# A change to a kernel

A Trainium2 kernel in raw Bass. Each change is traced through the code before it is run; then its result is given, and at the end why.

## The inputs

From the reference program:

~~~python
kernel_name = 'mk_metaformer_d1_conv_nhwc1024_r4_d81d26'
~~~

The reference program's inputs, by name, type and shape:

~~~text
x: float32 [1, 64, 32, 256]
L0_conv_pairs: float32 [1, 32, 32, 32]
L0_conv_ln_m_g: float32 [64]
L0_conv_ln_m_b: float32 [64]
L0_conv_ln_p_g: float32 [32]
L0_conv_ln_p_b: float32 [32]
L0_conv_Wq: float32 [64, 64]
L0_conv_Wk: float32 [64, 64]
L0_conv_Wv: float32 [64, 64]
L0_conv_Wg: float32 [64, 64]
L0_conv_bg: float32 [64]
L0_conv_Wb: float32 [32, 8]
L0_conv_Wo: float32 [64, 64]
L0_conv_bo: float32 [64]
L0_ffn_router_w: float32 [256, 8]
L0_ffn_router_b: float32 [8]
L0_ffn_gate_w: float32 [8, 256, 512]
L0_ffn_gate_b: float32 [8, 512]
L0_ffn_up_w: float32 [8, 256, 512]
L0_ffn_up_b: float32 [8, 512]
L0_ffn_down_w: float32 [8, 512, 256]
L0_ffn_down_b: float32 [8, 256]
~~~

## The kernel

This version passes the check below. Parts that the changes do not touch are left out, as marked.

~~~python
import concourse.bass as bass
from concourse import mybir
from contextlib import ExitStack
D_MODEL = 64
N_SEQ = 32
L_COL = 256
HEADS = 8
D_HEAD = D_MODEL // HEADS
P_DIM = 32
EXPERTS = 8
FF = 512
P = 128
N_HALF = N_SEQ // 2
QUADS = N_HALF // 4
L_HALF = L_COL // 2
GROUP = 4
CHUNK = 16
PAIR = 2 * CHUNK
PAIRS = L_COL // PAIR
TOK = CHUNK * N_SEQ
VCOL = D_HEAD + 1
Q_SCALE = float(D_HEAD) ** -0.5
TOKENS = D_MODEL * N_SEQ
# ... lines 24 to 30 stand in the diff
W_PIECE = W_EXP // 3
ASSIGN = TILES * TOP_K
PIECES = 4
PIECE = ASSIGN // PIECES
GATE_BANK = (0, 1, 2, 5, 6, 0, 1, 2)
ROW = L_COL + EXPERTS
EPS_COL = 1e-6
EPS_TOK = 1e-5
def build(nc, x, pairs, ln_m_g, ln_m_b, ln_p_g, ln_p_b, Wq, Wk, Wv, Wg, bg, Wb, Wo, bo,
          router_w, router_b, gate_w, gate_b, up_w, up_b, down_w, down_b, out):
    fp32, fp16, i32 = mybir.dt.float32, mybir.dt.float16, mybir.dt.int32
    ALU, ACT, AX = mybir.AluOpType, mybir.ActivationFunctionType, mybir.AxisListType
    ctx = ExitStack()
    with ctx:
# ... lines 45 to 48 left out
        x_rows = sb("x_rows", [P, N_HALF, L_COL])
        z_stack = sb("z_stack", [P, L_COL, N_SEQ], fp16)
# ... lines 51 to 53 left out
        z_two = sb("z_two", [P, 2, PAIR * N_SEQ], fp16)
# ... lines 55 to 63 left out
        q_hi, q_lo, k_hi, k_lo = (z_two[:, i, TOK * k:TOK * (k + 1)] for i in range(2) for k in range(2))
# ... lines 65 to 83 left out
        before = k_lo[:, 384:512]
        banks = ctx.enter_context(nc.psum_tensor("bank", [P, 8, 512], fp32))
        bank = [banks[:, i, :] for i in range(8)]
        order = (0, 2, 1, 3)
# ... lines 88 to 93 left out
        z_pair = [z_two[:, i, :] for i in range(2)]
# ... lines 95 to 102 left out
        x_col.append([t[:, L_COL * n:L_COL * (n + 1)] for t in (gate[:, 0, :], att_t) for n in range(2)])
# ... lines 104 to 138 left out
        gate_b_all = x_rows[:].rearrange("p n l -> p (n l)")
        up_b_all = v_flat[:, 0:EXPERTS * FF]
        down_b_all = et_flat
        x_t = [[half[:, TOK * k:TOK * k + TOK] for k in range(4)] for half in (qe_words, se_flat)]
        ws_flat = w_stage[:].rearrange("p k w -> p (k w)")
        def two(flat, at, size, dt=None, parts=None):
            out2 = []
            for i in range(2):
                t = flat[:, at + size * i:at + size * (i + 1)]
                t = t.bitcast(dt) if dt else t
                out2.append(t.rearrange("p (c t) -> p c t", c=parts) if parts else t)
            return out2
        xg = [ws_flat[:, ROW * i:ROW * (i + 1)] for i in range(4)]
        x_hi = two(ve_flat, 0, P, fp16, 2)
# ... lines 153 to 158 stand in the diff
        u_sum = [proj, att]
        t_hi, t_lo = ([qe_words[:, 512 * i + 256 * k:512 * i + 256 * (k + 1)].bitcast(fp16)
                       .rearrange("p (c t) -> p c t", c=4) for i in range(2)] for k in range(2))
        h_hi, h_lo = ([qe_words[:, 1024 + 512 * i + 256 * k:1024 + 512 * i + 256 * (k + 1)].bitcast(fp16)
                       for i in range(2)] for k in range(2))
        r_place = se_flat.bitcast(fp16).rearrange("p (c t a) -> p c t a", c=PIECES, a=PIECE)
        r_values = gate[:].rearrange("p a b -> p (a b)")[:, 400:].bitcast(fp16).rearrange("p (t a) -> p t a", a=ASSIGN)
        r_dense, r_share = (ws_flat[:, 2048 + 128 * i:2048 + 128 * (i + 1)].rearrange("p (n e) -> p n e", n=TILES)
                            for i in range(2))
        r_iota128 = att_t[:, 0:128].bitcast(i32)
        iota_f = att_t[:, 128:256]
        r_b, r_p = (att_t[:, 400 + 16 * i:416 + 16 * i].bitcast(fp16) for i in range(2))
        tid_h = att_t[:, 432:440].bitcast(fp16)
        r_number = ws_flat[:, 1024:2048].bitcast(i32).rearrange("p (t a) -> p t a", a=PIECE)
        r_count = ws_flat[:, 2304:2816].bitcast(fp16).rearrange("p (t a) -> p t a", a=PIECE)
# ... lines 174 to 179 left out
        pad_rows = att_t[:, 336:336 + BLOCKS]
# ... lines 181 to 201 left out
        t_gather, t_scatter, t_expert = (ga_flat[:, 64 * i:64 * i + BLOCKS].bitcast(i32) for i in range(3))
        t_landed = [ga_flat[:, 256 + 64 * i:256 + 64 * i + BLOCKS].bitcast(i32) for i in range(2)]
        t_weight = ga_flat[:, 192:192 + BLOCKS]
# ... lines 205 to 207 left out
                ins.then_inc(signal, 1)
                count[0] += 1
                eng.wait_ge(signal, count[0])
                return count[0]
            return step
        names = """
            const_p const_v z_in0 z_in1 dve_step x_in0 x_in1 x_in2 x_in3 par_in pairs_in pair_par_in r_in
            w_in0 w_in1 w_in2 w_prep ones_ready pair_v pool_pair root_out table_loaded
            stats_ready mean_ready negm_ready xcol_dve xcol_act cen_ready sq_ready sum_ready pair_stats
            ztok_ready zhi_ready zlo_pool zlo_dve ztr_ready zst_act zst_dve
            pe_prep pe_bias vec_copied bias_high bias_copied
            q_ps k_ps v_ps g_ps s_ps av_ps at_ps wo_ps
            q_ready k_ready max_ready sub_ready exp_ready et_ready v_copied v_in
# ... lines 221 to 227 stand in the diff
        token_rows = nc.dram_tensor("token_rows", (TOKENS, ROW), fp32, kind="Internal").ap()
        r_view = token_rows.rearrange("(d h n) l -> h d n l", h=2, n=N_HALF)
        block = ctx.enter_context(nc.Block())
        x_view = x[0].rearrange("d (h n) l -> h d n l", h=2)
        @block.sync
        def _(sp):
            for q in range(QUADS):
                for h in range(2):
                    sp.dma_start(x_rows[64 * h:64 * h + 64, 4 * q:4 * q + 4, :],
                                 x_view[h, :, 4 * q:4 * q + 4, :]).then_inc(s[f"x_in{q}"], 16)
            for h in range(2):
                rows = slice(64 * h, 64 * h + 64)
                for k, w in enumerate((Wq, Wk, Wv, Wg)):
                    sp.dma_start(w_raw[rows, 64 * k:64 * k + 64], w).then_inc(s["par_in"], 16)
# ... lines 242 to 286 left out
            sp.dma_start(gate_rows, gate_b).then_inc(s["rows_in"], 16)
            o_view = out[0:TOKENS, :].rearrange("(d h n) l -> h d n l", h=2, n=N_HALF)
            up_rows = up_b.rearrange("e i -> (e i)")
            for part in range(2):
                if part == 1:
                    sp.wait_ge(s["av_ps"], 2 * PAIRS)
                    for k in range(2):
                        half = slice(EXPERTS * FF // 2 * k, EXPERTS * FF // 2 * (k + 1))
                        sp.dma_start(up_b_all[:, half], up_rows[half].partition_broadcast(P)).then_inc(s["up_rows"], 16)
# ... lines 296 to 300 left out
            sp.dma_start(down_b_all, down_b.rearrange("e l -> (e l)").partition_broadcast(P)).then_inc(s["bias_rows"], 16)
            for part in range(2):
# ... lines 303 to 308 left out
                for h in range(2):
                    sp.dma_start(r_view[h, :, tiles, 0:L_COL], xn[64 * h:64 * h + 64, tiles, :])\
                        .then_inc(s["rows_out"], 16)
            sp.wait_ge(s["w_ready"], 4)
            for h in range(2):
                sp.dma_start(r_view[h, :, :, L_COL:ROW], r_dense[64 * h:64 * h + 64, :, :]).then_inc(s["dense_out"], 16)
# ... lines 315 to 324 left out
            for i in range(2):
                sp.wait_ge(s[f"y_landed{i}"], 16 + 16 * ((BLOCKS + 1 - i) // 2))
        @block.gpsimd
        def _(pool):
# ... lines 329 to 370 left out
            def gate_plus_one(j):
                pool.wait_ge(s["gate_ready"], j + 1)
                pool.tensor_scalar(gate[:, j % 2, :], gate[:, j % 2, :], 1.0, None, ALU.add).then_inc(s["gate_one"], 1)
            def weights_low(e, pieces):
                for k in pieces:
                    pool.wait_ge(s["w_hi_done"], 2 * e + k + 1)
                    hi = w_exp[:, bass.ds(e * 2 * W_EXP + k * W_PIECE, W_PIECE)]
                    lo = w_exp[:, bass.ds(e * 2 * W_EXP + W_EXP + k * W_PIECE, W_PIECE)]
                    pool.tensor_tensor(lo, w_stage[:, k, :], hi, ALU.subtract).then_inc(s["w_lo_done"], 1)
            def weights_split(e):
                k = 2
                pool.wait_ge(s[f"w_in{k}"], 16 * (e + 1))
                pool.tensor_copy(w_exp[:, bass.ds(e * 2 * W_EXP + k * W_PIECE, W_PIECE)], w_stage[:, k, :])\
                    .then_inc(s["w_hi_pool"], 1)
                pool.wait_ge(s["w_hi_pool"], e + 1)
                hi = w_exp[:, bass.ds(e * 2 * W_EXP + k * W_PIECE, W_PIECE)]
                lo = w_exp[:, bass.ds(e * 2 * W_EXP + W_EXP + k * W_PIECE, W_PIECE)]
# ... lines 388 to 391 left out
                weights_low(j, [0])
                if j + 1 < PAIRS:
                    gate_plus_one(j + 1)
                weights_low(j, [1])
                weights_split(j)
            for j in range(PAIRS):
                pool_step(j)
            n_r = [0]
            def table(ins):
                ins.then_inc(s["route_p"], 1)
                n_r[0] += 1
                pool.wait_ge(s["route_p"], n_r[0])
            pool.wait_ge(s["w_lo_done"], 3 * EXPERTS)
            table(pool.iota(r_number, pattern=[[1, P], [0, PIECE]], base=0, channel_multiplier=0))
# ... lines 406 to 414 stand in the diff
            table(pool.iota(r_iota128, pattern=[[1, P]], base=0, channel_multiplier=0))
            table(pool.iota(r_thr, pattern=[[P, TILES]], base=0, channel_multiplier=0))
            for h in range(2):
                table(pool.iota(r_tid[64 * h:64 * h + 64, :], pattern=[[1, TILES]], base=1 + N_HALF * h,
                                channel_multiplier=N_SEQ))
            table(pool.iota(r_rev, pattern=[[-1, EXPERTS]], base=EXPERTS, channel_multiplier=0))
            table(pool.memset(r_keep, 1.0))
# ... lines 422 to 427 stand in the diff
                                   ALU.subtract, ALU.mult).then_inc(s["xn_pool"], 1)
            pool.wait_ge(s["prob_ready"], 1)
            pool.tensor_scalar(r_den, r_exp, 1.0, None, ALU.add).then_inc(s["den_ready"], 1)
            weight = steps(pool, s["w_ready"])
            pool.wait_ge(s["wfirst_ready"], 1)
            weight(pool.tensor_tensor(r_w[:, TILES:2 * TILES], r_exp, r_w[:, 0:TILES], ALU.mult))
            by_token = [P, TILES, EXPERTS]
            weight(pool.tensor_tensor(r_dense, r_top[:, 0], r_w[:, 0:TILES].unsqueeze(2).broadcast_to(by_token),
                                      ALU.mult))
            weight(pool.tensor_tensor(r_share, r_top[:, 1], r_w[:, TILES:2 * TILES].unsqueeze(2)
                                      .broadcast_to(by_token), ALU.mult))
            weight(pool.tensor_tensor(r_dense, r_dense, r_share, ALU.add))
            pool.wait_ge(s["rows_out"], 64)
            pool.wait_ge(s["dense_out"], 32)
# ... lines 442 to 447 stand in the diff
                    pool.wait_ge(s["share_ready"], b - 3)
                pool.indirect_dma_start(xg[b % 4], None, token_rows,
                                        bass.IndirectOffsetOnAxis(t_gather[:, b:b + 1], 0))\
                    .then_inc(s[f"x_got{b % 4}"], 16)
            def scatter(b):
                landed = [pool.value_load(t_landed[i][0:1, b:b + 1], min_val=16, max_val=8 * BLOCKS + 24)
                          for i in range(2)] if b >= 1 else []
# ... lines 455 to 461 stand in the diff
            for b in range(BLOCKS):
                if b + 6 < BLOCKS:
                    gather(b + 6)
                if b == 0:
                    pool.wait_ge(s["landed_ready"], 2)
                scatter(b)
        @block.tensor
        def _(pe):
            def keep_warm(count, free_bank=bank[7]):
                for _ in range(count):
                    pe.matmul(free_bank[:], ident_h[:], ones_h[:].unsqueeze(1).broadcast_to([P, 4, P]),
                              start=True, stop=True)
            def fold_vectors():
                pe.wait_ge(s["par_in"], 16 * N_PAR)
# ... lines 476 to 480 left out
                for c in range(2):
                    mm = pe.matmul(bank[7][:, 8:16], minus_mean, rw_sb[:, c, :], start=(c == 0), stop=(c == 1))
                mm.then_inc(s["pe_prep"], 1)
            def pair_bias():
                pe.wait_ge(s["pair_v"], 2)
                for i in range(N_SEQ):
                    rows = slice(32 * (i // 8), 32 * (i // 8) + 32)
                    out_v = bank[6][rows, 0:64].rearrange("p (h i) -> p h i", i=8)
                    mm = pe.matmul(out_v[:, :, i % 8], pr[1][rows, i % 8, :], wb_sb[rows, :], start=True, stop=True)
                mm.then_inc(s["pe_bias"], 1)
            def centre(k):
# ... lines 492 to 500 left out
                for i in range(4):
                    mm = pe.matmul(bank[k][:, P * i:P * i + P], x_col[q][i][:, L_HALF * h:L_HALF * h + L_HALF],
                                   center, start=True, stop=True)
                mm.then_inc(s["cen_ready"], 1)
            def stack_tokens(k):
# ... lines 506 to 513 left out
                for t in range(8):
                    mm = pe.transpose(dst[:, P * t:P * t + P], z_parts[k][:, t, :, :].rearrange("p s d -> p (s d)"),
                                      ident_h[:])
                mm.then_inc(s["ztr_ready"], 1)
# ... lines 518 to 532 left out
            def project(j, z, first=False):
# ... lines 534 to 540 left out
                for k, ready in ((0, "q_ps"), (1, "k_ps")):
                    for w, st in ((w_hi, True), (w_lo, False)):
                        for c in range(2):
                            mm = pe.matmul(bank[k if first else 4 + k][64 * c:64 * c + 64, :],
                                           w[:, 64 * k:64 * k + 64],
                                           z[:, TOK * c:TOK * c + TOK], start=st, stop=not st)
                    mm.then_inc(s[ready], 1)
            def values(j, z):
                pe.wait_ge(s["q_ready"], j + 1)
                for t in range(8):
                    for w, st in ((w_hi, True), (w_lo, False)):
                        mm = pe.matmul(bank[4][:, D_MODEL * t:D_MODEL * t + D_MODEL],
                                       z[:, P * t:P * t + P], w[:, 128:192], start=st, stop=not st)
                mm.then_inc(s["v_ps"], 1)
            def gates(j, z):
                pe.wait_ge(s["k_ready"], GROUP * (j + 1))
                for w, st in ((w_hi, True), (w_lo, False)):
                    for c in range(2):
                        mm = pe.matmul(bank[5][64 * c:64 * c + 64, :], w[:, 192:256],
                                       z[:, TOK * c:TOK * c + TOK]
                                       .rearrange("p (q u n) -> p u q n", q=4, u=4), start=st, stop=not st)
                mm.then_inc(s["g_ps"], 1)
            def scores(j, par, first=False):
# ... lines 564 to 573 left out
                for q in range(4):
                    for u in range(4):
                        i = 4 * q + u
                        for c in range(2):
                            for g in range(2):
                                r0 = 64 * c + 32 * g
                                mm = pe.matmul(bank[2 * c + g][32 * u:32 * u + 32, P * q:P * q + P],
# ... lines 581 to 583 left out
                mm.then_inc(s["s_ps"], 1)
            def attend(j, c, par, first=False):
# ... lines 586 to 591 left out
                for h in range(HEADS):
                    for q in range(4):
                        mm = pe.matmul(av[32 * q:32 * q + 32, :, h, :],
                                       e_t[:, c, h // 4, P * q + 32 * (h % 4):P * q + 32 * (h % 4) + 32],
                                       v_tile[par][:, :, 4 * c + q, h, :], start=True, stop=True)
                mm.then_inc(s["av_ps"], 1)
            def turn_result(j):
                pe.wait_ge(s["norm_ready"], 2 * (j + 1))
                pe.wait_ge(s["x1_ready"], 1 + j)
                for u in range(4):
                    mm = pe.transpose(bank[7][:, P * u:P * u + P], att_n[:, u, :, :].rearrange("p c v -> p (c v)"),
                                      ident[:])
                mm.then_inc(s["at_ps"], 1)
            def project_out(j):
                pe.wait_ge(s["gated_ready"], j + 1)
                turned = att_t[:].rearrange("p (u q h n) -> p h q u n", u=4, q=4, h=2)
                for c in range(2):
                    for h in range(2):
                        mm = pe.matmul(bank[7][64 * h:64 * h + 64, 256 * c:256 * c + 256], wo_half2[:, c, :],
                                       turned[:, h], start=True, stop=True)
                mm.then_inc(s["wo_ps"], 1)
# ... lines 613 to 639 left out
            def router_tokens(c, k):
                if c == 1:
                    pe.wait_ge(s["rt_sb"], k + 1)
                for t in range(4):
                    mm = pe.transpose(bank[k][:, P * t:P * t + P], x_rows[:, 4 * k + t, P * c:P * c + P], ident[:])
                mm.then_inc(s["rt_ps"], 1)
            def router_logits(c, k):
                pe.wait_ge(s["rt_sb"], 4 * c + k + 1)
                mm = pe.matmul(bank[4][32 * k:32 * k + 32, :], rw_pad[:, c, :], x_t[c][k], start=(c == 0),
                               stop=(c == 1), skip_group_check=True)
                if c == 1 and k == 3:
                    mm.then_inc(s["logit_ps"], 1)
# ... lines 652 to 679 left out
            for k in range(4):
                mm = pe.transpose(bank[6][:, P * k:P * k + P], logit_t[:, P * k:P * k + P], ident[:])
            mm.then_inc(s["lt_ps"], 1)
            def gate_bias_rows(experts):
                for e in experts:
                    if e >= 5:
                        pe.wait_ge(s["gb_ready"], e - 4)
                    pe.matmul(bank[GATE_BANK[e]], ident[0:EXPERTS, e:e + 1].broadcast_to([EXPERTS, P]), gate_rows,
                              start=True, stop=True).then_inc(s["gb_ps"], 1)
            pe.wait_ge(s["rows_in"], 16)
# ... lines 690 to 696 left out
            pe.wait_ge(s["values_ready"], 1)
            for a in range(ASSIGN):
                if a % PIECE == 0:
                    pe.wait_ge(s["place_ready"], a // PIECE + 1)
                mm = pe.matmul(bank[4][:, 0:BLOCKS], r_place[:, a // PIECE, :, a % PIECE], r_values[:, :, a], start=(a == 0),
                               stop=(a == ASSIGN - 1))
            mm.then_inc(s["tab_ps"], 1)
            gate_bias_rows(range(6, EXPERTS))
            keep_warm(4)
            GU = [[bank[0], bank[1]], [bank[2], bank[3]]]
            XT, HT, YB = bank[4], bank[5], bank[6]
            expert_reg = [pe.alloc_register(f"pe_expert{i}") for i in range(4)]
            def load_expert(b, at):
                pe.reg_load(expert_reg[at], t_expert[0:1, bass.ds(b, 1)])
            def weights_of(at):
                return pe.snap(expert_reg[at], min_val=0, max_val=EXPERTS - 1) * (2 * W_EXP)
            def tokens_in(four, k, first=False):
# ... lines 714 to 717 left out
                for c in range(2):
                    mm = pe.transpose(XT[:, P * c:P * c + P], xg[k][:, P * c:P * c + P], ident[:])
                mm.then_inc(s["xt_ps"], 1)
            def hidden(b, par, k, e, first=False):
                if k == 0:
                    pe.wait_ge(s["xl_ready"], b + 1)
                if not first:
                    pe.wait_ge(s["gadd_ready"] if k == 0 else s["uadd_ready"], b - 1)
                n = 0
                for xs, w in ((x_hi, 0), (x_hi, 1), (x_lo, 0)):
                    for c in range(2):
                        mm = pe.matmul(GU[par][k][:], xs[par][:, c, :],
                                       w_exp[:, w * W_EXP + k * W_PIECE + c * FF:][:, bass.ds(e, FF)],
                                       start=(n == 0), stop=(n == 5))
                        n += 1
                mm.then_inc(s["gu_ps"], 1)
            def down(turn, par, e, first=False, last=False):
                b = 2 * turn + par
                if last:
# ... lines 737 to 744 stand in the diff
                        if last:
                            pe.wait_ge(s["hl_ready"], b + 1)
# ... lines 747 to 753 stand in the diff
                mm.then_inc(s["y_ps"], 1)
            def pe_block(turn, k, four, first=False, more=True):
                n, par = 2 * turn + k % 2, k % 2
                e1 = weights_of(k)
                hidden(n, par, 0, e1)
                if more:
                    tokens_in(four + k // 3, (k + 1) % 4)
                    load_expert(n + 1, (k + 1) % 4)
                hidden(n, par, 1, e1)
                down(turn - 1, par, weights_of((k + 2) % 4), first=first)
            pe.wait_ge(s["tables_ready"], 1)
            for b in range(3):
                load_expert(b, b)
            tokens_in(0, 0, first=True)
            keep_warm(4)
            pe.wait_ge(s["gb_ready"], EXPERTS)
# ... lines 770 to 788 left out
            for c in range(4):
                mm = pe.transpose(HT[:, P * c:P * c + P], h_sb[0][:, P * c:P * c + P], ident[:])
            mm.then_inc(s["ht_ps"], 1)
            down(BLOCKS // 2 - 1, 1, weights_of(1))
            down(BLOCKS // 2, 0, weights_of(2), last=True)
        @block.scalar
        def _(act):
# ... lines 796 to 809 left out
            for n in (4, 5, 6, 7, 14, 15):
                act.activation(x_col[n // 4][n % 4], x_rows[:, n, :], ACT.Identity, bias=neg_mean[:, n:n + 1],
                               scale=rs_col[:, n:n + 1]).then_inc(s["xcol_act"], 1)
            def squared(k):
# ... lines 814 to 816 left out
                act.activation(squares[k % QUADS], bank[k], ACT.Square, scale=1.0 / 8).then_inc(s["sq_ready"], 1)
# ... lines 818 to 820 left out
            def high_parts(k):
                act.wait_ge(s["ztok_ready"], k + 1)
                act.activation(z_parts[k][:, :, 0, :], z_tok[k].rearrange("p (t d) -> p t d", t=8),
                               ACT.Copy).then_inc(s["zhi_ready"], 1)
            def stack_out(k):
                h, q = stages[k]
                act.wait_ge(s["ztr_ready"], k + 1)
                act.activation(z_stack_v[:, h, :, :, 4 * q:4 * q + 4],
                               stacked[k].bitcast(fp16).rearrange("p (i h l) -> p l h i", i=4, h=2),
                               ACT.Copy).then_inc(s["zst_act"], 1)
            def bias_high():
                act.wait_ge(s["pe_bias"], 1)
                bias_v = bias_t[0:32, :].rearrange("p (h i) -> p h i", i=N_SEQ)
                for i in range(4):
                    rows, cols = slice(32 * i, 32 * i + 32), slice(8 * i, 8 * i + 8)
                    act.activation(bias_v[:, :, cols], bank[6][rows, 0:64].rearrange("p (h i) -> p h i", i=8),
                                   ACT.Copy).then_inc(s["bias_high"], 1)
# ... lines 838 to 847 left out
            def values_out(j):
# ... lines 849 to 851 left out
                act.activation(v_heads[:, :, :, 0:D_HEAD], bank[4].rearrange("p (t h c) -> p t h c", t=8, h=HEADS),
                               ACT.Copy).then_inc(s["v_copied"], 1)
            def gate_tanh(j):
# ... lines 855 to 857 left out
                act.activation(gate[:, j % 2, :], bank[5], ACT.Tanh, bias=gb_col, scale=0.5)\
                    .then_inc(s["gate_ready"], 1)
            def queries_out(j):
# ... lines 861 to 865 left out
                act.activation(q_sb[j % 2], bank[4 if j else 0], ACT.Identity, bias=qb_col, scale=Q_SCALE)\
                    .then_inc(s["q_ready"], 1)
            def keys_out(j):
# ... lines 869 to 871 left out
                for h in range(GROUP):
                    act.activation(k_exp[:, h, :], bank[5 if j else 1], ACT.Identity, bias=kb_head[:, h:h + 1],
                                   scale=head_mask[:, h:h + 1]).then_inc(s["k_ready"], 1)
# ... lines 875 to 877 left out
            def weights_high(e, k):
                act.wait_ge(s[f"w_in{k}"], 16 * (e + 1))
                act.activation(w_exp[:, bass.ds(e * 2 * W_EXP + k * W_PIECE, W_PIECE)], w_stage[:, k, :],
                               ACT.Copy).then_inc(s["w_hi_done"], 1)
# ... lines 882 to 906 left out
            def tokens_out(c, k):
                act.wait_ge(s["rt_ps"], 4 * c + k + 1)
                act.activation(x_t[c][k], bank[k][:], ACT.Copy).then_inc(s["rt_sb"], 1)
# ... lines 910 to 913 left out
            def normalised(n):
                act.activation(xn[:, n, :], x_rows[:, n, :], ACT.Identity, bias=neg_mean[:, n:n + 1],
                               scale=rs_col[:, n:n + 1]).then_inc(s["xn_act"], 1)
# ... lines 917 to 924 left out
            act.activation(logit_t, bank[4][:], ACT.Copy).then_inc(s["lt_ready"], 1)
# ... lines 926 to 934 left out
            for e in range(EXPERTS):
                act.wait_ge(s["gb_ps"], e + 1)
                act.activation(gate_b_all[:, FF * e:FF * (e + 1)], bank[GATE_BANK[e]], ACT.Copy).then_inc(s["gb_ready"], 1)
            act.wait_ge(s["tables_ready"], 1)
            def tokens_high(b, par, first=False):
# ... lines 940 to 942 left out
                act.activation(x_hi[par], bank[4][:, 0:L_COL].rearrange("p (c t) -> p c t", c=2),
                               ACT.Copy).then_inc(s["xh_ready"], 1)
            def share_of(b):
                e = act.value_load(t_expert[0:1, b:b + 1], min_val=0, max_val=EXPERTS - 1)
                act.activation(t_weight[:, b:b + 1], xg[b % 4][:, L_COL:][:, bass.ds(e, 1)], ACT.Copy)\
# ... lines 948 to 953 left out
            def hidden_high(b):
                par = b % 2
                if b == BLOCKS - 1:
                    act.wait_ge(s["ht_ps"], 1)
                    act.wait_ge(s["y_ps"], b - 1)
                    act.activation(t_hi[par], bank[5][:].rearrange("p (c t) -> p c t", c=4),
                                   ACT.Copy).then_inc(s["hh_ready"], 1)
                    return
                act.wait_ge(s["h_ready"], b + 1)
                if b >= 2:
                    act.wait_ge(s[f"th_in{par}"], 16 * (b // 2))
                act.activation(h_hi[par], h_sb[par], ACT.Copy).then_inc(s["hh_ready"], 1)
            def weigh(b):
# ... lines 967 to 975 stand in the diff
            tokens_high(1, 1, first=True)
            share_of(1)
            silu(0, 0, first=True)
            for n in range(1, BLOCKS):
                hidden_high(n - 1)
                if n + 1 < BLOCKS:
                    tokens_high(n + 1, (n + 1) % 2)
                    share_of(n + 1)
# ... lines 984 to 991 stand in the diff
        def _(dve):
            step = steps(dve, s["dve_step"])
            n_v = [0]
            def const(ins):
                ins.then_inc(s["const_v"], 1)
                n_v[0] += 1
            def rsqrt(k, y, v, eps, sd, t, ready):
                dve.wait_ge(s["root_out"], k + 1)
                step(dve.reciprocal(y, sd))
                step(dve.scalar_tensor_tensor(out=t, in0=v, scalar=eps, in1=y, op0=ALU.add, op1=ALU.mult))
                step(dve.scalar_tensor_tensor(out=t, in0=t, scalar=-0.5, in1=y, op0=ALU.mult, op1=ALU.mult))
                last = dve.scalar_tensor_tensor(out=y, in0=t, scalar=1.5, in1=y, op0=ALU.add, op1=ALU.mult)
                if ready:
                    last.then_inc(ready, 1)
                else:
                    step(last)
            const(dve.memset(ones_h[:], 1.0))
            step(dve.memset(minus_mean, -1.0 / L_COL))
# ... lines 1010 to 1017 left out
            const(dve.tensor_tensor(center, center, ident[:], ALU.add))
# ... lines 1019 to 1043 left out
            dve.tensor_scalar(pr[1], pr[1], pair_g, pair_b, ALU.mult, ALU.add).then_inc(s["pair_v"], 1)
# ... lines 1045 to 1061 left out
            def token_sums(h):
                for k in range(QUADS * h, QUADS * (h + 1)):
                    dve.wait_ge(s["sq_ready"], k + 1)
                    dve.tensor_reduce(sum_tok[h][:, 8 * (k % QUADS):8 * (k % QUADS) + 8],
                                      squares[k % QUADS].rearrange("p (t d) -> p t d", t=8),
                                      AX.X, ALU.add).then_inc(s["sum_ready"], 1)
# ... lines 1068 to 1085 left out
            def copy_vectors():
# ... lines 1087 to 1091 left out
                step(dve.tensor_scalar(gb_col, bank[7][:, 3:4], bg_col, 0.5, ALU.add, ALU.mult))
                dve.tensor_tensor(rw_sb, rw_sb, bank[7][:, 8:16].unsqueeze(1).broadcast_to([P, 2, EXPERTS]),
                                  ALU.add).then_inc(s["vec_copied"], 1)
# ... lines 1095 to 1134 left out
            def apply_gate(j):
# ... lines 1136 to 1139 left out
                dve.scalar_tensor_tensor(out=att_t[:], in0=bank[7], scalar=vb_col, in1=gate[:, j % 2, :],
                                         op0=ALU.add, op1=ALU.mult).then_inc(s["gated_ready"], 1)
            def add_rows(j):
                dve.wait_ge(s["wo_ps"], j + 1)
                dst = x_rows[:, :, PAIR * j:PAIR * (j + 1)]
                dve.scalar_tensor_tensor(out=dst, in0=bank[7].rearrange("p (l n) -> p n l", l=PAIR),
                                         scalar=bo_col, in1=dst, op0=ALU.add, op1=ALU.add).then_inc(s["x1_ready"], 1)
# ... lines 1147 to 1171 left out
            head, tail = slice(0, L_COL - 2 * PAIR), slice(L_COL - 2 * PAIR, L_COL)
# ... lines 1173 to 1178 left out
            add_rows(PAIRS - 1)
            dve.wait_ge(s["x1_ready"], 1 + PAIRS)
            for n in range(TILES):
                dve.bn_stats(bn2[:, n, 6:12], x_rows[:, n, tail]).then_inc(s["stats_ready"], 1)
            dve.wait_ge(s["stats_ready"], 3 * TILES)
            for n in range(TILES):
                dve.bn_aggr(mv[:, n, :], bn2[:, n, :]).then_inc(s["mean_ready"], 1)
            dve.wait_ge(s["mean_ready"], 2 * TILES)
            dve.wait_ge(s["route_p"], N_TABLES)
            step(dve.tensor_copy(iota_f, r_iota128))
            step(dve.tensor_copy(thr_f, r_thr))
            step(dve.tensor_copy(tid_h, r_tid))
            step(dve.tensor_copy(rev_f, r_rev))
            rsqrt(4, rs_col, mv[:, :, 1], EPS_TOK, sd_col, tmp_col, None)
# ... lines 1193 to 1200 stand in the diff
            rev_b = rev_f.unsqueeze(1).broadcast_to(all_experts)
            by_tile = bank[6][:].rearrange("p (t k e) -> p k t e", t=4, k=4)[:, :, :, 0:EXPERTS]
            step(dve.tensor_tensor(r_logit.rearrange("p (k t) e -> p k t e", k=4), by_tile,
                                   rs_col.rearrange("p (k t) -> p k t", k=4).unsqueeze(3)
                                   .broadcast_to([P, 4, 4, EXPERTS]), ALU.mult))
            step(dve.tensor_tensor(r_logit, r_logit, rb_row.unsqueeze(1).broadcast_to(all_experts), ALU.add))
            for k, (among, largest) in enumerate(((r_logit, r_m1), (r_rest, r_m2))):
                step(dve.tensor_reduce(largest, among, AX.X, ALU.max))
                step(dve.tensor_tensor(r_mark, among, largest.unsqueeze(2).broadcast_to(all_experts), ALU.is_equal))
                step(dve.tensor_tensor(r_mark, r_mark, rev_b, ALU.mult))
                step(dve.tensor_reduce(r_first, r_mark, AX.X, ALU.max))
                step(dve.tensor_tensor(r_top[:, k], r_first.unsqueeze(2).broadcast_to(all_experts), rev_b,
                                       ALU.is_equal))
                if k == 0:
                    step(dve.scalar_tensor_tensor(out=r_rest, in0=r_top[:, 0], scalar=-3.0e38, in1=r_logit,
                                                  op0=ALU.mult, op1=ALU.add))
            step(dve.tensor_tensor(r_sel.rearrange("p (e n) -> p n e", e=EXPERTS), r_top[:, 0], r_top[:, 1], ALU.add))
            dve.tensor_tensor_scan(r_incl, r_keep, r_sel, 0.0, ALU.mult, ALU.add).then_inc(s["sel_ready"], 1)
# ... lines 1219 to 1222 left out
            step(dve.tensor_reduce(r_nb, r_cmp, AX.X, ALU.add))
            step(dve.tensor_tensor_scan(r_cum, r_one8, r_nb, 0.0, ALU.mult, ALU.add))
            step(dve.tensor_tensor(r_base, r_cum, r_nb, ALU.subtract))
            step(dve.scalar_tensor_tensor(out=r_slot.rearrange("p (e n) -> p e n", e=EXPERTS),
                                          in0=r_base.unsqueeze(2).broadcast_to([P, EXPERTS, TILES]),
                                          scalar=float(SLOT),
                                          in1=bank[3][:, 0:128].rearrange("p (e n) -> p e n", e=EXPERTS),
                                          op0=ALU.mult, op1=ALU.add))
# ... lines 1231 to 1234 left out
            step(dve.tensor_reduce(r_slots, r_tmp.rearrange("p k n e -> p (k n) e"), AX.X, ALU.add))
            step(dve.tensor_copy(r_ints[:, 0:32], r_slots))
            step(dve.tensor_scalar(r_ints[:, 64:96], r_ints[:, 0:32], 7, None, ALU.logical_shift_right))
            step(dve.tensor_scalar(r_ints[:, 32:64], r_ints[:, 0:32], SLOT - 1, None, ALU.bitwise_and))
# ... lines 1239 to 1247 left out
            dve.tensor_tensor(values, values, tid_h.unsqueeze(1).unsqueeze(1).broadcast_to(by_token), ALU.mult)\
                .then_inc(s["values_ready"], 1)
            for c in range(PIECES):
                dve.tensor_tensor(r_place[:, c], r_count,
                                  r_p[:, PIECE * c:PIECE * (c + 1)].unsqueeze(1).broadcast_to([P, P, PIECE]),
                                  ALU.is_equal).then_inc(s["place_ready"], 1)
            dve.wait_ge(s["tab_ps"], 1)
            tok = bank[4][:, 0:BLOCKS]
            empty = r_tab[:, 128:128 + BLOCKS]
            dve.tensor_scalar(t_gather, tok, -1.0, 0.0, ALU.add, ALU.max).then_inc(s["gather_ready"], 1)
            step(dve.scalar_tensor_tensor(out=empty, in0=tok, scalar=0.0, in1=pad_rows, op0=ALU.is_equal, op1=ALU.mult))
            step(dve.scalar_tensor_tensor(out=t_scatter, in0=empty, scalar=-1.0, in1=tok, op0=ALU.add, op1=ALU.add))
            step(dve.tensor_tensor(r_ecmp, iota_f[:, 0:BLOCKS].unsqueeze(2).broadcast_to([P, BLOCKS, EXPERTS]),
                                   r_cum.unsqueeze(1).broadcast_to([P, BLOCKS, EXPERTS]), ALU.is_ge))
            step(dve.tensor_reduce(r_tab[:, 0:BLOCKS], r_ecmp, AX.X, ALU.add))
            dve.tensor_scalar(t_expert, r_tab[:, 0:BLOCKS], EXPERTS - 1.0, None, ALU.min)\
                .then_inc(s["tables_ready"], 1)
            dve.wait_ge(s["tables_ready"], 1)
# ... lines 1266 to 1268 left out
            step(dve.tensor_reduce(before_e, r_ecmp, AX.X, ALU.add))
            step(dve.scalar_tensor_tensor(out=before_e, in0=iota_f[:, 0:BLOCKS], scalar=r_cum[:, EXPERTS - 1:EXPERTS],
                                          in1=before_e, op0=ALU.is_lt, op1=ALU.mult))
            for i in range(2):
                step(dve.tensor_scalar(ints, before_e, 1.0 - i, None, ALU.add))
                step(dve.tensor_scalar(ints, ints, 1, None, ALU.logical_shift_right))
                step(dve.tensor_copy(halves[i], ints))
                dve.tensor_scalar(t_landed[i], halves[i], 16.0, 16.0, ALU.mult, ALU.add).then_inc(s["landed_ready"], 1)
            def tokens_low(b, par, first=False):
                dve.wait_ge(s["xh_ready"], b + 1)
                dve.tensor_tensor(x_lo[par], bank[4][:, 0:L_COL].rearrange("p (c t) -> p c t", c=2), x_hi[par],
                                  ALU.subtract).then_inc(s["xl_ready"], 1)
            expert_reg = [dve.alloc_register(f"dve_expert{i}") for i in range(4)]
            def load_expert(b, at):
                dve.reg_load(expert_reg[at], t_expert[0:1, bass.ds(b, 1)])
            def expert_of(at):
                return dve.snap(expert_reg[at], min_val=0, max_val=EXPERTS - 1)
            def gate_bias(b, par, e, first=False):
# ... lines 1287 to 1289 left out
                dve.tensor_tensor(g_sum[par], bank[2 * par][:], gate_b_all[:, bass.ds(e * FF, FF)], ALU.add)\
                    .then_inc(s["gadd_ready"], 1)
            def up_bias(b, par, e, first=False):
                dve.wait_ge(s["gu_ps"], 2 * b + 2)
                dve.tensor_tensor(u_sum[par], bank[2 * par + 1][:], up_b_all[:, bass.ds(e * FF, FF)], ALU.add)\
                    .then_inc(s["uadd_ready"], 1)
            def gated(b, par, first=False):
                dve.wait_ge(s["silu_ready"], b + 1)
                dve.wait_ge(s["uadd_ready"], b + 1)
                if not first:
                    dve.wait_ge(s["hl_ready"], b - 1)
                dve.tensor_tensor(h_sb[par], g_silu[par], u_sum[par], ALU.mult).then_inc(s["h_ready"], 1)
            def hidden_low(turn, par, first=False):
                b = 2 * turn + par
                dve.wait_ge(s["hh_ready"], b + 1)
                if not first:
                    dve.wait_ge(s[f"tl_in{par}"], 16 * turn)
                dve.tensor_tensor(h_lo[par], h_sb[par], h_hi[par], ALU.subtract).then_inc(s["hl_ready"], 1)
            def last_hidden_low(b, par):
# ... lines 1309 to 1317 stand in the diff
                if first <= 1:
                    hidden_low(turn + par - 1, 1 - par, first=(first == 1))
                else:
                    hidden_low(turn + par - 1, 1 - par, first=True)
                e = expert_of(k)
                gate_bias(n, par, e, first=(first == 2))
                if more:
                    tokens_low(n + 1, 1 - par)
                up_bias(n, par, e)
                if more:
                    load_expert(n + 1, (k + 1) % 4)
                gated(n, par, first=(first == 2))
                if first <= 1:
                    down_bias(n - 2, par, expert_of((k + 2) % 4))
# ... lines 1332 to 1335 left out
            e0 = expert_of(0)
            dve.wait_ge(s["bias_rows"], 16)
            dve.wait_ge(s["gb_ready"], EXPERTS)
            gate_bias(0, 0, e0, first=True)
            dve.wait_ge(s["up_rows"], 32)
            up_bias(0, 0, e0)
            gated(0, 0, first=True)
            dve_block(0, 1, first=2)
            dve_block(1, 2, first=1)
            dve_block(1, 3)
            dve_block(2, 0)
            dve_block(2, 1)
            with dve.Fori(0, BODY - 1) as i:
                dve_block(2 * i + 3, 2)
                dve_block(2 * i + 3, 3)
                dve_block(2 * i + 4, 0)
                dve_block(2 * i + 4, 1)
# ... lines 1353 to 1359 stand in the diff
        'L0_ffn_down_w', 'L0_ffn_down_b']
def kernel(**inputs):
    import numpy as _np
    import concourse.bacc as _bacc
    from concourse import mybir as _mybir
    from concourse.bass_utils import run_bass_kernel_spmd as _run
    nc = _bacc.Bacc("TRN2", target_bir_lowering=False, num_devices=1)
    arrays, args = {}, []
    for name in _INS:
        a = _np.ascontiguousarray(inputs[name])
        arrays[f"in_{name}_dram"] = a
        args.append(nc.dram_tensor(f"in_{name}_dram", a.shape, _mybir.dt.from_np(a.dtype), kind="ExternalInput").ap())
    args.append(nc.dram_tensor("out_dram", (TOKENS + SLOTS, L_COL), _mybir.dt.float32, kind="ExternalOutput").ap())
    build(nc, *args)
    r = _run(nc, [arrays], core_ids=[0])
    return r.results[0]["out_dram"][:TOKENS].reshape(1, D_MODEL, N_SEQ, L_COL)
~~~

## The check

Each version is built for the chip and then run in the instruction-level simulator with its race detector on. The run must end, and the outputs must be finite and agree with the reference within bounds. A version can fail by a data race, a semaphore race, a deadlock, NaN or inf, wrong values, a read of memory that it has not written, or a refusal by the build. The simulator fills memory that was never written with NaN and refuses most reads of bytes that still belong to an earlier tile. The race detector takes semaphore waits and drains, with what follows from them, as order. Queue order serves between TensorE's matmuls and transposes, except in the row-tile case below; on another engine it does not order a compute instruction's write after an earlier compute instruction's read, whatever the distance. It also counts as data races, when nothing orders them, two engines on one PSUM bank and 32-partition quadrant, reads included; two matmuls from different row tiles of one tiling mode into one bank and quadrant; and two Pool instructions in which different Q7 cores both read or both write the same 16 partitions, the cores being counted from each operand's start partition. A wait on an engine's compute instruction covers its earlier compute instructions. Most reads of SBUF or PSUM bytes last written under another tensor's name are refused, padding included.

## Change 1, to the kernel above

~~~diff
--- before.py
+++ after.py
@@ -24,7 +24,7 @@
 TILES = TOKENS // P
 TOP_K = 2
 SLOT = P
-SLOTS = 2 * SLOT
+SLOTS = 4 * SLOT
 BLOCKS = (TOKENS * TOP_K + EXPERTS * (SLOT - 1)) // SLOT
 BODY = (BLOCKS - 3) // 4
 W_EXP = 2 * 2 * FF + (FF // P) * L_COL
@@ -153,6 +153,9 @@
         x_lo = two(ve_flat, 256, P, fp16, 2)
         y_sum = two(ws_flat, 4 * ROW, L_COL)
         yw = two(z_two[:, 0, :].bitcast(fp32), 0, L_COL)
+        yw_last = two(z_two[:, 1, :].bitcast(fp32), 0, L_COL)
+        def weighed(b):
+            return yw_last[b - (BLOCKS - 2)] if b >= BLOCKS - 2 else yw[b % 2]
         h_sb = two(ws_flat, 2048, FF)
         g_sum = two(se_flat, 0, FF)
         g_silu = two(se_flat, 1024, FF)
@@ -221,7 +224,7 @@
             rden_ready norm_ready gate_ready gate_one gated_ready x1_ready w_hi_done w_hi_pool w_lo_done
             rw_ready rt_ps rt_sb logit_ps lt_ready lt_ps rs_ready xn_act xn_pool rows_out x1_out
             route_p sel_ready route_ps shift_ready prob_ready den_ready wfirst_ready w_ready
-            dense_out values_ready place_ready tab_ps gather_ready tables_ready rows_in gb_ps gb_ready bias_rows up_rows
+            dense_out values_ready place_ready tab_ps gather_ready tables_ready rows_in gb_ps gb_ready bias_rows pad_out up_rows
             x_got0 x_got1 x_got2 x_got3 share_ready xt_ps xh_ready xl_ready gu_ps gadd_ready silu_ready uadd_ready
             h_ready ht_ps hh_ready hl_ready th_in0 th_in1 tl_in0 tl_in1 y_ps yadd_ready y_ready y_landed0 y_landed1 landed_ready""".split()
         s = {n: sem(n) for n in names}
@@ -406,9 +409,6 @@
             table(pool.tensor_copy(r_count, r_number))
             pool.wait_ge(s["x1_ready"], 1 + PAIRS)
             table(pool.memset(ws_flat[:, 0:L_COL], 0.0))
-            for i in range(2):
-                pool.dma_start(out[TOKENS + SLOT * i:TOKENS + SLOT * (i + 1), :], ws_flat[:, 0:L_COL])\
-                    .then_inc(s[f"y_landed{i}"], 16)
             table(pool.memset(before, 0.0))
             table(pool.affine_select(out=before, in_=before, compare_op=ALU.is_ge, fill=-1.0, base=-1,
                                      pattern=[[1, P]], channel_multiplier=-1))
@@ -422,6 +422,9 @@
             table(pool.memset(r_keep.rearrange("p (e n) -> p e n", e=EXPERTS)[:, :, 0:1], 0.0))
             table(pool.memset(r_one8, 1.0))
             assert n_r[0] == N_TABLES
+            for i in range(4):
+                pool.dma_start(out[TOKENS + SLOT * i:TOKENS + SLOT * (i + 1), :], ws_flat[:, 0:L_COL])\
+                    .then_inc(s[f"y_landed{i}" if i < 2 else "pad_out"], 16)
             pool.wait_ge(s["rs_ready"], 1)
             for n in range(TILES - 4, TILES):
                 pool.tensor_scalar(xn[:, n, :], x_rows[:, n, :], mv[:, n, 0:1], rs_col[:, n:n + 1],
@@ -442,6 +445,7 @@
             pool.wait_ge(s["x1_out"], 64)
             for i in range(2):
                 pool.wait_ge(s[f"y_landed{i}"], 16)
+            pool.wait_ge(s["pad_out"], 32)
             pool.wait_ge(s["gather_ready"], 1)
             def gather(b):
                 if b >= 4:
@@ -455,7 +459,7 @@
                 pool.wait_ge(s["y_ready"], b + 1)
                 for i in range(len(landed)):
                     pool.wait_ge(s[f"y_landed{i}"], landed[i])
-                pool.indirect_dma_start(out, bass.IndirectOffsetOnAxis(t_scatter[:, b:b + 1], 0), yw[b % 2], None,
+                pool.indirect_dma_start(out, bass.IndirectOffsetOnAxis(t_scatter[:, b:b + 1], 0), weighed(b), None,
                                         compute_op=ALU.add).then_inc(s[f"y_landed{b % 2}"], 16)
             for b in range(6):
                 gather(b)
@@ -737,8 +741,9 @@
                     pe.wait_ge(s["hh_ready"], b + 1)
                 else:
                     pe.wait_ge(s[f"th_in{par}"], 16 * (turn + 1))
-                if not first:
+                if not first and not last:
                     pe.wait_ge(s["yadd_ready"], b)
+                y_bank = XT if last else YB
                 n = 0
                 for hs, w in ((t_hi, 0), (t_hi, 1), (t_lo, 0)):
                     if hs is t_lo:
@@ -747,7 +752,7 @@
                         else:
                             pe.wait_ge(s[f"tl_in{par}"], 16 * (turn + 1))
                     for c in range(4):
-                        mm = pe.matmul(YB[:, 0:L_COL], hs[par][:, c, :],
+                        mm = pe.matmul(y_bank[:, 0:L_COL], hs[par][:, c, :],
                                        w_exp[:, w * W_EXP + 2 * W_PIECE + c * L_COL:][:, bass.ds(e, L_COL)],
                                        start=(n == 0), stop=(n == 11))
                         n += 1
@@ -967,9 +972,9 @@
                 par = b % 2
                 act.wait_ge(s["yadd_ready"], b + 1)
                 act.wait_ge(s["share_ready"], b + 1)
-                if b >= 2:
+                if 2 <= b < BLOCKS - 2:
                     act.wait_ge(s[f"y_landed{par}"], 16 + 16 * (b // 2))
-                act.activation(yw[par], y_sum[par], ACT.Copy, scale=t_weight[:, bass.ds(b, 1)])\
+                act.activation(weighed(b), y_sum[par], ACT.Copy, scale=t_weight[:, bass.ds(b, 1)])\
                     .then_inc(s["y_ready"], 1)
             tokens_high(0, 0, first=True)
             share_of(0)
@@ -984,8 +989,8 @@
                 silu(n, n % 2, first=(n == 1))
                 if n >= 3:
                     weigh(n - 3)
+            hidden_high(BLOCKS - 1)
             weigh(BLOCKS - 3)
-            hidden_high(BLOCKS - 1)
             weigh(BLOCKS - 2)
             weigh(BLOCKS - 1)
         @block.vector
@@ -1193,8 +1198,8 @@
             dve.scalar_tensor_tensor(out=neg_mean, in0=mv[:, :, 0], scalar=-1.0, in1=rs_col,
                                      op0=ALU.mult, op1=ALU.mult).then_inc(s["rs_ready"], 1)
             step(dve.tensor_copy(spare_row, small_i[:, 0:1]))
-            for i in range(2):
-                at = pad_rows[:, i:BLOCKS:2]
+            for i, at in enumerate((pad_rows[:, 0:BLOCKS - 2:2], pad_rows[:, 1:BLOCKS - 2:2],
+                                    pad_rows[:, BLOCKS - 2:BLOCKS - 1], pad_rows[:, BLOCKS - 1:BLOCKS])):
                 step(dve.tensor_scalar(at, spare_row.broadcast_to(at.shape), float(TOKENS + 1 + SLOT * i), None, ALU.add))
             dve.wait_ge(s["lt_ps"], 1)
             all_experts = [P, TILES, EXPERTS]
@@ -1309,9 +1314,11 @@
                 dve.wait_ge(s["hh_ready"], b + 1)
                 dve.tensor_tensor(t_lo[par], bank[5][:].rearrange("p (c t) -> p c t", c=4), t_hi[par],
                                   ALU.subtract).then_inc(s["hl_ready"], 1)
-            def down_bias(b, par, e, first=False):
+            def down_bias(b, par, e, last=False):
                 dve.wait_ge(s["y_ps"], b + 1)
-                dve.tensor_tensor(y_sum[par], bank[6][:, 0:L_COL], down_b_all[:, bass.ds(e * L_COL, L_COL)], ALU.add)\
+                if last:
+                    dve.wait_ge(s["y_ready"], b - 1)
+                dve.tensor_tensor(y_sum[par], bank[4 if last else 6][:, 0:L_COL], down_b_all[:, bass.ds(e * L_COL, L_COL)], ALU.add)\
                     .then_inc(s["yadd_ready"], 1)
             def dve_block(turn, k, first=0, more=True):
                 n, par = 2 * turn + k % 2, k % 2
@@ -1353,7 +1360,7 @@
             dve_block(BLOCKS // 2, 2, more=False)
             last_hidden_low(BLOCKS - 1, 0)
             down_bias(BLOCKS - 2, 1, expert_of(1))
-            down_bias(BLOCKS - 1, 0, expert_of(2))
+            down_bias(BLOCKS - 1, 0, expert_of(2), last=True)
 _INS = ['x', 'L0_conv_pairs', 'L0_conv_ln_m_g', 'L0_conv_ln_m_b', 'L0_conv_ln_p_g', 'L0_conv_ln_p_b', 'L0_conv_Wq',
         'L0_conv_Wk', 'L0_conv_Wv', 'L0_conv_Wg', 'L0_conv_bg', 'L0_conv_Wb', 'L0_conv_Wo', 'L0_conv_bo',
         'L0_ffn_router_w', 'L0_ffn_router_b', 'L0_ffn_gate_w', 'L0_ffn_gate_b', 'L0_ffn_up_w', 'L0_ffn_up_b',
~~~

### Trace

1. The hunks in order, with constants BLOCKS = (4096 + 8·127)//128 = 39, so b = 38 is par 0 and b = 37 is par 1.
 - `SLOTS = 4 * SLOT`: `out` grows to 2048 + 512 rows.
 - `yw_last`, `weighed(b)`: two fp32 views of `z_two[:, 1, :]`, used for b = 37 and 38.
 - New semaphore `pad_out`.
 - The zeroing DMAs of the pad rows move behind all tables and become four; two of them signal `pad_out`.
 - Pool waits `pad_out` 32 before the first gather.
 - The scatter reads `weighed(b)`.
 - `down(last)`: no `yadd_ready` wait, output in bank 4 (`XT`) instead of bank 6.
 - `weigh`: `y_landed` wait dropped for b = 37 and 38, output `weighed(b)`.
 - ACT tail: `hidden_high(38)` goes ahead of `weigh(36)`.
 - `pad_rows` filled with four regions.
 - `down_bias(last)`: waits `y_ready` b-1, reads bank 4.

2. Shapes of the views. `z_two` is [P, 2, 1024] fp16, so row 1 is 512 fp32 words; `two(..., 0, L_COL)` gives 0:256 and 256:512, which fit. For b = 37 the index is 0, for b = 38 it is 1. Every `weigh` and `scatter` runs with a Python integer b, so the comparison is legal.

3. Who else holds row 1 of `z_two`? The tuple order makes it `k_hi`, `k_lo`, and `before = k_lo[:, 384:512]` lies in its last words. `before` is written by Pool before its tables end, and by its name and shape it feeds the routing. DVE goes on from routing to `tables_ready`, for which ACT waits before its first `tokens_high`. `weigh(37)` comes far after that. Lines with further aliases are left out, so a live expert-phase tenant cannot be excluded from them; every expert-phase buffer printed is elsewhere (`ve_flat`, `ws_flat`, `se_flat`, `qe_words`, `ga_flat` among others). The write and the DMA read use the same tensor name.

4. Pad rows. `0:37:2` covers 0..36 (19 columns), `1:37:2` covers 1..35 (18), then 37 and 38; 39 in total, none missed. Region i starts at value 2049 + 128·i, and `t_scatter` takes 1 off. With the row number 0..127 the last row is 2048 + 384 + 127 = 2559, inside the 2560 rows. The broadcast to [P, 1] is legal. These values are exact in fp32.

5. Zeroing DMAs. The source `ws_flat[:, 0:L_COL]` is memset inside `table`, which waits for it. Could a later table overwrite the zeros before the moved read? Before the change the DMA was in flight over those same tables with no wait, so such an overlap would already have been a race. `gather(0)` overwrites `xg[0]` = 0:264, and Pool first waits `y_landed0`, `y_landed1` at 16 and `pad_out` at 32, which is the full sum of two DMAs. Thus both the source reuse and the first accumulate into the pads are ordered.

6. Does dropping the landed wait in `weigh(37)` and `weigh(38)` leave buffers or DRAM rows unordered? `yw_last[0]` and `[1]` are each written once, so no reuse exists. That wait also kept scatters b and b-2 apart on their shared pad rows. Now 35 and 37 use regions 1 and 2, and 36 and 38 use regions 0 and 3. Blocks 0..36 still keep the wait: `weigh(36)` needs `y_landed0` ≥ 16 + 16·18 = 304, the initial 16 and scatters 0..34. Real tokens of one expert are distinct, and tokens of earlier experts are covered by `t_landed`.

7. Scatters 35 and 37 may now be in flight on `y_landed1` at once. The Trainium skill's DMA page warns that a shared semaphore can reach an intermediate count by the later DMA's partial increments. Which wait lies between? Only scatter 38's `landed[1]`. If block 38 were used and the earlier experts held 36 or 37 blocks, it would wait for 304, but then scatter 37 is of the same expert and waits for the same 304 before it is issued, so 37's increments cannot help meet it. Block 38 is used only when the experts need all 39 blocks, that is a padding total of 7·128 = 896 out of at most 1016. For ordinary drawn routing the padding is near 508, or about 36 blocks. For an unused block `is_lt` against the total multiplies `before_e` by 0, so both waits are 16, met before the first gather. Block 37, if used, issues before its own increment exists, so its wait is clean.

8. SP's final waits: y_landed0 at 16 + 16·20 = 336 and y_landed1 at 16 + 16·19 = 320. Each is the whole sum of all increments, so overlap of 35 and 37 cannot satisfy it early.

9. Bank 4 under `down(38)`. Its last users are the transposes of block 38, ACT `tokens_high(38)` and DVE `tokens_low(38)`. PE's `hidden(38)` waits `xl_ready` 39, which closes the DVE read; `hh_ready` 39 comes after `tokens_high(38)` on ACT and closes the ACT read. `start=(n == 0)` clears the bank's bits. DVE reads it only after `y_ps` 39. The dropped `yadd_ready` 38 protected bank 6, which this matmul no longer writes; `down(37)` keeps its wait.

10. The ACT reorder and `y_sum`. Formerly `hh_ready` 39 followed `weigh(36)`, and DVE's `last_hidden_low` wait on it covered the reads of both `y_sum` halves. Now it precedes `weigh(36)`. `down_bias(37)` overwrites `y_sum[1]`, last read by `weigh(35)`, which runs in the n = 38 trip before `hidden_high(38)`: still covered. `down_bias(38)` overwrites `y_sum[0]`, read by `weigh(36)`: the new `dve.wait_ge(s["y_ready"], b - 1)` is 37, meaning weigh 0..36. Covered exactly.
 `down_bias(36)` follows `gated(38)`, which waits `silu_ready` 39; `weigh(34)` precedes `silu(38)` on ACT.

11. Deadlock? `hidden_high(38)` needs `ht_ps` 1 and `y_ps` 37. Those need `gated(38)` and `down(36)`; the latter needs `yadd_ready` 36, that is `down_bias(35)`. None needs `weigh(36)`. `weigh(36)` then needs `yadd_ready` 37 from `down_bias(36)` and scatter 34 landed; scatter 34 needs `y_ready` 35, already given. `down_bias(38)` waits for `weigh(36)`, which does not wait for it. `weigh(38)` follows `yadd_ready` 39. No cycle appears.

12. Operand reuse in the tail: `t_hi[0]` is rewritten after `y_ps` 37, so `down(36)` has finished; `t_lo[0]` follows through `hh_ready`. The changed signature of `down_bias` fits the printed calls: three positional arguments, or `last=True`.

13. The riskiest new access is the write of `y_sum[0]` by `down_bias(38)`, closed by `y_ready` ≥ 37. For the shared `y_landed1`, scatter 37's own wait comes before its increments exist (step 7). The remaining doubt is the hidden aliases of `z_two`. The forecast is a pass.

Verdict before the run: it passes the check (chance of passing: 86 in 100).

### Result

The version passed the check. It also gave the right result on a Trainium2 chip.

## Why change 1 passed

A near version failed with a data race:

~~~text
RaceCondition: Single-core race (core 0)
READ(out_dram) without proper synchronization with prior op WRITE(out_dram) that updates y_landed0 to 320, but this READ only waited on y_landed0 >= 304. Both are SDMA packets (numbered per (queue, engine) ring, over the whole run, in the order their producers registered them): prior is packet #77 on SWDGE queue 0 (qPoolDynamic) engine 1; current is packet #79 on SWDGE queue 0 (qPoolDynamic) engine 1: same ring (engine 1), but no packet from #77 up to (not including) #79 carries DMB, and a bit on the later packet itself orders nothing before it. Remedy: DMB on the earlier packet (or one betwee [cut]
[cut]
~~~

From that version to this one:

~~~diff
--- before.py
+++ after.py
@@ -25,5 +25,5 @@
 TOP_K = 2
 SLOT = P
-SLOTS = 2 * SLOT
+SLOTS = 4 * SLOT
 BLOCKS = (TOKENS * TOP_K + EXPERTS * (SLOT - 1)) // SLOT
 BODY = (BLOCKS - 3) // 4
@@ -225,5 +225,5 @@
             rw_ready rt_ps rt_sb logit_ps lt_ready lt_ps rs_ready xn_act xn_pool rows_out x1_out
             route_p sel_ready route_ps shift_ready prob_ready den_ready wfirst_ready w_ready
-            dense_out values_ready place_ready tab_ps gather_ready tables_ready rows_in gb_ps gb_ready bias_rows up_rows
+            dense_out values_ready place_ready tab_ps gather_ready tables_ready rows_in gb_ps gb_ready bias_rows pad_out up_rows
             x_got0 x_got1 x_got2 x_got3 share_ready xt_ps xh_ready xl_ready gu_ps gadd_ready silu_ready uadd_ready
             h_ready ht_ps hh_ready hl_ready th_in0 th_in1 tl_in0 tl_in1 y_ps yadd_ready y_ready y_landed0 y_landed1 landed_ready""".split()
@@ -410,7 +410,4 @@
             pool.wait_ge(s["x1_ready"], 1 + PAIRS)
             table(pool.memset(ws_flat[:, 0:L_COL], 0.0))
-            for i in range(2):
-                pool.dma_start(out[TOKENS + SLOT * i:TOKENS + SLOT * (i + 1), :], ws_flat[:, 0:L_COL])\
-                    .then_inc(s[f"y_landed{i}"], 16)
             table(pool.memset(before, 0.0))
             table(pool.affine_select(out=before, in_=before, compare_op=ALU.is_ge, fill=-1.0, base=-1,
@@ -426,4 +423,7 @@
             table(pool.memset(r_one8, 1.0))
             assert n_r[0] == N_TABLES
+            for i in range(4):
+                pool.dma_start(out[TOKENS + SLOT * i:TOKENS + SLOT * (i + 1), :], ws_flat[:, 0:L_COL])\
+                    .then_inc(s[f"y_landed{i}" if i < 2 else "pad_out"], 16)
             pool.wait_ge(s["rs_ready"], 1)
             for n in range(TILES - 4, TILES):
@@ -446,4 +446,5 @@
             for i in range(2):
                 pool.wait_ge(s[f"y_landed{i}"], 16)
+            pool.wait_ge(s["pad_out"], 32)
             pool.wait_ge(s["gather_ready"], 1)
             def gather(b):
@@ -1198,6 +1199,6 @@
                                      op0=ALU.mult, op1=ALU.mult).then_inc(s["rs_ready"], 1)
             step(dve.tensor_copy(spare_row, small_i[:, 0:1]))
-            for i in range(2):
-                at = pad_rows[:, i:BLOCKS:2]
+            for i, at in enumerate((pad_rows[:, 0:BLOCKS - 2:2], pad_rows[:, 1:BLOCKS - 2:2],
+                                    pad_rows[:, BLOCKS - 2:BLOCKS - 1], pad_rows[:, BLOCKS - 1:BLOCKS])):
                 step(dve.tensor_scalar(at, spare_row.broadcast_to(at.shape), float(TOKENS + 1 + SLOT * i), None, ALU.add))
             dve.wait_ge(s["lt_ps"], 1)
~~~

The change drops the `y_landed` wait from `weigh(37)` and `weigh(38)`. In the code before it, that wait also held scatter b behind scatter b-2, and those two accumulate into the same pad rows.

What keeps it right is the four-way fill of `pad_rows`: columns 37 and 38 get their own regions, from `pad_rows[:, BLOCKS - 2:BLOCKS - 1]` and `pad_rows[:, BLOCKS - 1:BLOCKS]`, inside `SLOTS = 4 * SLOT`. Scatter 37 then shares no pad row with 35, nor 38 with 36. The two extra regions are zeroed under `pad_out`, and Pool waits for 32 before the first gather.

The near version still had `pad_rows[:, i:BLOCKS:2]`. Its message names a READ of `out_dram` that waited for `y_landed0 >= 304`, against a WRITE that brings it to 320. The zeroing gives 16 and the even scatters 0 to 36 are 19, so 320 is scatter 36 landing; 304 is scatter 34. The later reader is likely the accumulate of scatter 38. An accumulating DMA reads its destination and writes it later, and nothing holds the bytes between; the DMA skill page requires a wait on the earlier semaphore. The message agrees: the same ring does not order them.

The trace in hindsight. The forecast was right. Steps 4 and 6 decided it: separate pad regions for 37 and 38, and the old wait recognised as what kept b and b-2 apart. Step 6 overstates one range: blocks 2 to 36 keep the wait, since blocks 0 and 1 never had it, and nothing rests on that. Recounted: 19 + 18 + 1 + 1 = 39 columns, last row 2559, final waits 336 and 320. The pass settles for this input and simulator the doubt about other tenants of row 1 of `z_two` (step 3, resting on left-out alias lines) and the deadlock question of step 11. Step 5 leaned partly on the earlier code's behaviour and on unprinted table addresses. Step 7's estimate "about 36 blocks" is a guess about routing; the shared `y_landed1` case with all 39 blocks in use is not shown by any run printed.

To carry over. When a buffer-reuse wait on an accumulating scatter's semaphore is removed because the source buffer is now private, check whether that wait also ordered the destination rows shared by the two scatters, padding rows included.
